# A change to a kernel

A Trainium2 kernel in Tile for eight cores. Each change is traced through the code before it is run; then its result is given, and at the end why.

## The inputs

From the reference program:

~~~python
kernel_name = 'mk_audio_tower_d1_tok_audfeat1024_r4_880198'
~~~

The reference program's inputs, by name, type and shape, before any split over the cores:

~~~text
x: bfloat16 [8, 750, 256]
L0_tok_conv_w: bfloat16 [256, 256, 2]
L0_tok_conv_b: bfloat16 [256]
L0_tok_ln_gamma: bfloat16 [256]
L0_tok_ln_beta: bfloat16 [256]
L0_attn_W_qkv: bfloat16 [256, 3072]
L0_attn_W_out: bfloat16 [1024, 256]
L0_ffn_router_w: bfloat16 [256, 8]
L0_ffn_router_b: bfloat16 [8]
L0_ffn_w1: bfloat16 [8, 256, 2048]
L0_ffn_b1: bfloat16 [8, 2048]
L0_ffn_w2: bfloat16 [8, 1024, 256]
L0_ffn_b2: bfloat16 [8, 256]
~~~

## The kernel

This version passes the check below.

~~~python
from contextlib import ExitStack
import concourse.bass as bass
from concourse import mybir
from concourse.libnrt import PhysicalAddress, get_dma_mask_from_physical, logical_to_physical_core_id
BF = mybir.dt.bfloat16
F32 = mybir.dt.float32
F16 = mybir.dt.float16
I32 = mybir.dt.int32
ALU = mybir.AluOpType
ACT = mybir.ActivationFunctionType
EngineType = mybir.EngineType
AX = mybir.AxisListType
P = 125
NT = 3
T = 375
NE = 8
CAP = 128
EPS = 1e-5
WORST = CAP
OFF = [0, 0, 375]
def input_shard_spec():
    return {"x": (("core_a", "core_b", "hbm"), None, None)}
def kernel(tc, ins, outs):
    nc = tc.nc
    out = outs[0]
    x = ins["x"]
    with (
        tc.sbuf_pool(name="const", bufs=1) as cp,
        tc.sbuf_pool(name="work", bufs=2) as wp,
        tc.psum_pool(name="psm", bufs=4) as pm,
    ):
        es = ExitStack()
        pb = es.enter_context(tc.psum_pool(name="psb", bufs=2))
        ap_ = es.enter_context(tc.sbuf_pool(name="early", bufs=1))
        def mm_tile(shape, dtype=F32):
            return pm.tile(shape, dtype, name="mm", tag="mm")
        onesf = cp.tile([128, 128], BF, name="onesf")
        nc.vector.memset(onesf[:], 1.0)
        ident = cp.tile([128, 128], BF, name="ident")
        nc.gpsimd.affine_select(
            out=ident[:], in_=onesf[:], pattern=[[-1, 128]], compare_op=ALU.is_equal, fill=0.0, base=0,
            channel_multiplier=1,
        )
        half = cp.tile([128, 128], BF, name="half")
        nc.vector.tensor_scalar(out=half[:], in0=ident[:], scalar1=0.5, scalar2=None, op0=ALU.mult)
        neghalf = cp.tile([128, 1], F32, name="neghalf")
        nc.vector.memset(neghalf[:], -0.5)
        wsrc = cp.tile([128, 512], BF, name="wsrc")
        nc.vector.memset(wsrc[:], 0.0)
        def keep_warm(n, cols=512):
            for _ in range(n):
                w = pm.tile([128, 512], F32, name="mm", tag="mm")
                nc.tensor.matmul(w[:, 0:cols], lhsT=wsrc[:, 0:128], rhs=wsrc[:, 0:cols], start=True, stop=True)
        warm_act = cp.tile([1, 1], F32, name="warm_act")
        nc.vector.memset(warm_act[:], 0.0)
        nc.scalar.activation(out=warm_act[:], in_=warm_act[:], func=ACT.Exp)
        rows = cp.tile([128, 768], BF, name="rows")
        nc.vector.memset(rows[:], 0.0)
        xv = x[0, :, :].flatten().rearrange("(c p f) -> p c f", c=NT, p=P)
        x_sb = ap_.tile([P, NT, 512], BF, name="x_sb")
        cw_sb = ap_.tile([128, 2, 512], BF, name="cw_sb")
        nc.sync.dma_start(
            out=cw_sb[:],
            in_=ins["L0_tok_conv_w"][:, :, :].flatten().rearrange("(c p f) -> p c f", c=2, p=128),
        )
        nc.sync.dma_start(out=x_sb[:, 0, :], in_=xv[:, 0, :])
        nc.sync.dma_start(out=x_sb[:, 1:3, :], in_=xv[:, 1:3, :])
        nc.sync.dma_start(out=rows[0:1, 0:256], in_=ins["L0_tok_conv_b"][None, :])
        nc.sync.dma_start(out=rows[0:1, 256:512], in_=ins["L0_tok_ln_gamma"][None, :])
        nc.sync.dma_start(out=rows[0:1, 512:768], in_=ins["L0_tok_ln_beta"][None, :])
        wqkv = ap_.tile([128, 2, 3072], BF, name="wqkv")
        wqv = ins["L0_attn_W_qkv"].rearrange("(k p) f -> p k f", p=128)
        for s3 in (0, 1, 2):
            nc.sync.dma_start(out=wqkv[:, :, s3 * 1024:(s3 + 1) * 1024], in_=wqv[:, :, s3 * 1024:(s3 + 1) * 1024])
        rbp = cp.tile([128, 1, NE], BF, name="rbp")
        nc.gpsimd.memset(rbp[:], 0.0)
        nc.gpsimd.dma_start(out=rbp[0:1, 0, :], in_=ins["L0_ffn_router_b"][None, :])
        wout = cp.tile([128, 8, 256], BF, name="wout")
        nc.sync.dma_start(out=wout[:], in_=ins["L0_attn_W_out"].rearrange("(k p) f -> p k f", p=128))
        rw = cp.tile([128, 2, 8], BF, name="rw")
        nc.sync.dma_start(out=rw[:], in_=ins["L0_ffn_router_w"].rearrange("(k p) f -> p k f", p=128))
        b1s = cp.tile([8, 2048], BF, name="b1s")
        nc.sync.dma_start(out=b1s[:], in_=ins["L0_ffn_b1"][:, :])
        b2s = cp.tile([8, 256], BF, name="b2s")
        nc.sync.dma_start(out=b2s[:], in_=ins["L0_ffn_b2"][:, :])
        w1 = cp.tile([128, NE, 2, 2048], BF, name="w1")
        w2 = cp.tile([128, NE, 8, 256], BF, name="w2")
        for e in range(NE):
            nc.sync.dma_start(
                out=w1[:, e, :, :], in_=ins["L0_ffn_w1"][e, :, :].rearrange("(k p) f -> p k f", p=128)
            )
            nc.sync.dma_start(
                out=w2[:, e, :, :], in_=ins["L0_ffn_w2"][e, :, :].rearrange("(k p) f -> p k f", p=128)
            )
        ut = cp.tile([128, 128], BF, name="ut")
        nc.gpsimd.affine_select(
            out=ut[:], in_=onesf[:], pattern=[[1, 128]], compare_op=ALU.is_gt, fill=0.0, base=0,
            channel_multiplier=-1,
        )
        iota = cp.tile([128, NE * CAP], F16, name="iota")
        nc.gpsimd.iota(iota[:], pattern=[[1, NE * CAP]], base=0, channel_multiplier=0,
                       allow_small_or_imprecise_dtypes=True)
        iem8 = cp.tile([128, NE], F32, name="iem8")
        nc.gpsimd.iota(iem8[:], pattern=[[1, NE]], base=-8, channel_multiplier=0,
                       allow_small_or_imprecise_dtypes=True)
        eoff = cp.tile([128, NT, NE], BF, name="eoff")
        nc.gpsimd.memset(eoff[:], 0.0)
        nc.gpsimd.iota(eoff[0:1, :, :], pattern=[[0, NT], [CAP, NE]], base=0, channel_multiplier=0,
                       allow_small_or_imprecise_dtypes=True)
        pidx = cp.tile([128, NE], F32, name="pidx")
        nc.gpsimd.iota(pidx[:], pattern=[[CAP, NE]], base=0, channel_multiplier=1,
                       allow_small_or_imprecise_dtypes=True)
        identh = cp.tile([128, 128], F16, name="identh")
        nc.gpsimd.tensor_copy(identh[:], ident[:])
        cwt = ap_.tile([128, 2, 2, 256], BF, name="cwt")
        xt = ap_.tile([128, NT, 4, P], BF, name="xt")
        def x_transpose(c):
            tp = mm_tile([128, 4, 128], BF)
            for q in range(4):
                nc.tensor.transpose(tp[:, q, 0:P], x_sb[:, c, q * 128:(q + 1) * 128], ident[0:P, 0:P])
            (nc.scalar.copy if c else nc.vector.tensor_copy)(xt[:, c, :, :], tp[:, :, 0:P])
        cbig = pb.tile([P, 2, 512], F32, name="cbig", tag="big")
        cbig2 = pb.tile([P, 2, 512], F32, name="cbig", tag="big")
        cps = [cbig[:, 0, 0:256], cbig2[:, 0, 0:256], mm_tile([P, 256])[:]]
        def conv(c):
            ps = cps[c]
            for k in range(2):
                for ih in range(2):
                    q = k * 2 + ih
                    nc.tensor.matmul(ps, lhsT=xt[:, c, q, :], rhs=cwt[:, k, ih, :], start=(q == 0), stop=False,
                                     skip_group_check=(q != 0))
                    nc.tensor.matmul(ps[:, ih * 128:(ih + 1) * 128], lhsT=xt[:, c, q, :], rhs=half[:],
                                     start=False, stop=False, skip_group_check=True)
            nc.tensor.matmul(ps, lhsT=onesf[:, 0:P], rhs=rows[:, 0:256], start=False, stop=True)
        with tc.manual_schedule(engines={EngineType.PE}):
            keep_warm(4)
            keep_warm(1, 256)
            cwv = cw_sb[:].rearrange("p c (i k) -> p c k i", k=2)
            for k in range(2):
                tp = mm_tile([128, 2, 256], BF)
                for ih in range(2):
                    for oc in range(2):
                        nc.tensor.transpose(
                            tp[:, ih, oc * 128:(oc + 1) * 128], cwv[:, oc, k, ih * 128:(ih + 1) * 128], ident[:]
                        )
                (nc.vector.tensor_copy if k else nc.scalar.copy)(cwt[:, k, :, :], tp[:])
            gb = cp.tile([128, 512], F32, name="gb")
            g_ps = mm_tile([128, 512])
            x_transpose(0)
            keep_warm(1)
            keep_warm(1, 256)
            x_transpose(1)
            conv(0)
            nc.tensor.matmul(g_ps[:], lhsT=onesf[:], rhs=rows[:, 256:768], start=True, stop=True)
            nc.scalar.copy(gb[:], g_ps[:])
            conv(1)
            x_transpose(2)
            conv(2)
            keep_warm(13)
        class LN:
            def __init__(self, src):
                self.src = src
            def stats(self):
                self.st = wp.tile([P, nc.vector.BN_STATS_DIM], F32, name="st", bufs=4)
                nc.vector.bn_stats(out=self.st[:], in_=self.src)
            def aggr(self, pool_eps=True):
                mv = wp.tile([P, nc.vector.BN_AGGR_DIM], F32, name="mv", bufs=6)
                nc.vector.bn_aggr(out=mv[:], in_=self.st[:])
                rstd = wp.tile([P, 1], F32, name="rstd", bufs=6)
                (nc.gpsimd if pool_eps else nc.vector).tensor_scalar(
                    out=rstd[:], in0=mv[:, 1:2], scalar1=EPS, scalar2=None, op0=ALU.add)
                self.pow = nc.gpsimd.tensor_tensor(out=rstd[:], in0=rstd[:], in1=neghalf[0:P, :], op=ALU.pow)
                self.mu, self.rstd = mv[:, 0:1], rstd[:]
            def apply(self, dst):
                nc.vector.tensor_scalar(out=dst, in0=self.src, scalar1=self.mu, scalar2=self.rstd,
                                        op0=ALU.subtract, op1=ALU.mult)
            def apply_act(self, dst):
                nb = wp.tile([P, 1], F32, name="nb", bufs=3)
                nc.gpsimd.tensor_scalar(out=nb[:], in0=self.mu, scalar1=self.rstd, scalar2=-1.0,
                                        op0=ALU.mult, op1=ALU.mult)
                nc.scalar.activation(out=dst, in_=self.src, func=ACT.Identity, bias=nb[:], scale=self.rstd)
        def transpose_to(dstT, src, c):
            tp = mm_tile([128, 2, 128], BF)
            for k in range(2):
                nc.tensor.transpose(tp[:, k, 0:P], src[0:P, c, k * 128:(k + 1) * 128], ident[0:P, 0:P])
            nc.scalar.copy(dstT[:, :, c * P:(c + 1) * P], tp[:, :, 0:P])
        h = cp.tile([P, NT, 256], F32, name="h")
        n1 = ap_.tile([P, NT, 256], BF, name="n1")
        nT = ap_.tile([128, 2, T], BF, name="nT")
        la = [LN(cps[c]) for c in range(NT)]
        lb = [LN(h[:, c, :]) for c in range(NT)]
        t1s = [wp.tile([P, 256], F32, name="t1", bufs=3) for c in range(NT)]
        def ln_t(c):
            nc.vector.scalar_tensor_tensor(out=t1s[c][:], in0=cps[c], scalar=la[c].mu, in1=gb[0:P, 0:256],
                                           op0=ALU.subtract, op1=ALU.mult)
        def ln_h(c):
            nc.vector.scalar_tensor_tensor(out=h[:, c, :], in0=t1s[c][:], scalar=la[c].rstd,
                                           in1=gb[0:P, 256:512], op0=ALU.mult, op1=ALU.add)
        vaug = cp.tile([P, NT, 16, 65], BF, name="vaug")
        nc.gpsimd.memset(vaug[:, :, :, 64:65], 1.0)
        qk = cp.tile([128, 2, 8, T], BF, name="qk")
        def qk_proj(hp):
            for s in range(2):
                ps = mm_tile([128, T])
                for k in range(2):
                    col = s * 1024 + hp * 128
                    nc.tensor.matmul(ps[:], lhsT=wqkv[:, k, col:col + 128], rhs=nT[:, k, :], start=(k == 0),
                                     stop=(k == 1))
                (nc.scalar.copy if s == 0 else nc.vector.tensor_copy)(qk[:, s, hp, :], ps[:])
        def v_proj(c, half_):
            ps = mm_tile([P, 512])
            for k in range(2):
                col = 2048 + half_ * 512
                nc.tensor.matmul(ps[:], lhsT=nT[:, k, c * P:(c + 1) * P], rhs=wqkv[:, k, col:col + 512],
                                 start=(k == 0), stop=(k == 1))
            (nc.scalar.copy if half_ == 0 else nc.vector.tensor_copy)(
                vaug[:, c, half_ * 8:(half_ + 1) * 8, 0:64], ps[:].rearrange("p (h d) -> p h d", d=64))
        with tc.manual_schedule(engines={EngineType.DVE, EngineType.Pool, EngineType.PE}):
            la[0].stats()
            la[0].aggr(False)
            ln_t(0)
            la[1].stats()
            la[1].aggr()
            ln_h(0)
            ln_t(1)
            lb[0].stats()
            lb[0].aggr(False)
            la[2].stats()
            la[2].aggr()
            ln_h(1)
            ln_t(2)
            lb[1].stats()
            lb[0].apply_act(n1[:, 0, :])
            transpose_to(nT, n1, 0)
            lb[1].aggr(False)
            ln_h(2)
            lb[2].stats()
            lb[2].aggr(False)
            lb[1].apply(n1[:, 1, :])
            v_proj(0, 0)
            transpose_to(nT, n1, 1)
            lb[2].apply(n1[:, 2, :])
            v_proj(0, 1)
            transpose_to(nT, n1, 2)
            v_proj(1, 0)
            qk_proj(0)
            v_proj(1, 1)
            hhi = ap_.tile([P, NT, 256], BF, name="hhi")
            hlo = ap_.tile([P, NT, 256], BF, name="hlo")
            for c in range(NT):
                nc.gpsimd.tensor_copy(hhi[:, c, :], h[:, c, :])
                nc.gpsimd.tensor_tensor(out=hlo[:, c, :], in0=h[:, c, :], in1=hhi[:, c, :], op=ALU.subtract)
        O = ap_.tile([P, NT, 1024], BF, name="O")
        OT = cp.tile([128, 8, T], BF, name="OT")
        rall = cp.tile([P, 8, 2, 3, 1], F32, name="rall")
        pts = {}
        pta = [ap_.tile([P, 2, 512], BF, name=f"pta{i}") for i in range(3)]
        ptb = [ap_.tile([P, 2, 256], BF, name=f"ptb{i}") for i in range(3)]
        for a_, b_ in zip(pta, ptb):
            nc.gpsimd.memset(a_[:, :, 500:512], 0.0)
            nc.gpsimd.memset(b_[:, :, 250:256], 0.0)
        def qk_block(dst, hp, j):
            lo = j * P
            for hh in range(2):
                b = hh * 64
                nc.tensor.matmul(dst[:, hh, :], lhsT=qk[b:b + 64, 1, hp, lo:lo + P], rhs=qk[b:b + 64, 0, hp, lo:T],
                                 start=True, stop=True)
        def mask(blk):
            nc.gpsimd.affine_select(out=blk, in_=blk, pattern=[[0, 2], [1, P]], compare_op=ALU.is_ge, fill=0.0,
                                    base=0, channel_multiplier=-1)
        def scores_02(hp):
            pt = pts[hp][0]
            sc = pb.tile([P, 2, 512], F32, name="sc", tag="big")
            qk_block(sc[:, :, 0:375], hp, 0)
            qk_block(sc[:, :, 375:500], hp, 2)
            nc.scalar.activation(out=pt[:, :, 0:500], in_=sc[:, :, 0:500], func=ACT.Exp, scale=0.125)
            mask(pt[:, :, 0:P])
            mask(pt[:, :, 375:375 + P])
        def scores_1(hp):
            pts[hp] = pta[hp % 3], ptb[hp % 3]
            pt1 = pts[hp][1]
            sc = pb.tile([P, 2, 512], F32, name="sc", tag="big")
            qk_block(sc[:, :, 0:250], hp, 1)
            nc.scalar.activation(out=pt1[:, :, 0:250], in_=sc[:, :, 0:250], func=ACT.Exp, scale=0.125)
            mask(pt1[:, :, 0:P])
        def attend(hp):
            pt, pt1 = pts.pop(hp)
            av = mm_tile([128, 2, 3, 65])
            for hh in range(2):
                for i in range(3):
                    for j in range(i + 1):
                        o = OFF[j] + (i - j) * P
                        nc.tensor.matmul(av[:, hh, i, :], lhsT=(pt1 if j == 1 else pt)[:, hh, o:o + 128], rhs=vaug[:, j, hp * 2 + hh, :],
                                         start=(j == 0), stop=(j == i))
            r = rall[:, hp, :, :, :]
            nc.vector.reciprocal(r, av[0:P, :, :, 64:65])
            nc.vector.tensor_tensor(
                out=O[:, :, hp * 128:(hp + 1) * 128].rearrange("p i (h d) -> p h i d", h=2),
                in0=av[0:P, :, :, 0:64], in1=r.to_broadcast([P, 2, 3, 64]), op=ALU.mult,
            )
        def o_transpose(hp, src, act=False):
            tp = mm_tile([128, 3, 128], BF)
            for i in range(3):
                nc.tensor.transpose(tp[:, i, 0:P], src[0:P, i, hp * 128:(hp + 1) * 128], ident[0:P, 0:P])
            (nc.scalar.copy if act else nc.vector.tensor_copy)(OT[:, hp, :].rearrange("p (i t) -> p i t", i=3), tp[:, :, 0:P])
        h2 = cp.tile([P, NT, 256], F32, name="h2")
        n2 = cp.tile([128, NT, 256], BF, name="n2")
        nc.gpsimd.memset(n2[:], 0.0)
        slot = cp.tile([128, NT, 1], F32, name="slot")
        nc.gpsimd.memset(slot[:], -1.0)
        n2T = cp.tile([128, 2, T], BF, name="n2T")
        b1T = cp.tile([128, 16, NE], F32, name="b1T")
        wps = []
        def b1_transpose():
            tp = mm_tile([128, 16, 16], BF)
            for m in range(16):
                nc.tensor.transpose(tp[:, m, 0:8], b1s[:, m * 128:(m + 1) * 128], ident[0:8, 0:8])
            nc.vector.tensor_copy(b1T[:], tp[:, :, 0:8])
        def out_proj(c, hps_, first=False):
            if first:
                nc.tensor.matmul(wps[c], lhsT=ident[0:P, 0:P], rhs=hhi[:, c, :], start=True, stop=False)
                nc.tensor.matmul(wps[c], lhsT=ident[0:P, 0:P], rhs=hlo[:, c, :], start=False, stop=False)
            for hp in hps_:
                nc.tensor.matmul(wps[c], lhsT=OT[:, hp, c * P:(c + 1) * P], rhs=wout[:, hp, :], start=False,
                                 stop=(hp == 7))
        with tc.manual_schedule(engines={EngineType.PE}):
            scores_1(0)
            scores_02(0)
            qk_proj(1)
            v_proj(2, 0)
            v_proj(2, 1)
            qk_proj(2)
            for hp in range(7):
                scores_1(hp + 1)
                scores_02(hp + 1)
                if hp < 5:
                    qk_proj(hp + 3)
                if hp == 6:
                    scr = cp.tile([1, 1], F32, name="scr")
                    nc.scalar.activation(out=scr[:], in_=pts[7][0][0:1, 0, 490:491], func=ACT.Sigmoid)
                attend(hp)
                if hp:
                    o_transpose(hp - 1, O)
                if hp == 5:
                    b1_transpose()
            wob = pb.tile([P, 2, 512], F32, name="wob", tag="big")
            wob2 = pb.tile([P, 2, 512], F32, name="wob", tag="big")
            wps += [wob[:, 0, 0:256], wob2[:, 0, 0:256], mm_tile([P, 256])[:]]
            out_proj(0, range(6), True)
            attend(7)
            o_transpose(6, O, True)
            out_proj(1, range(6), True)
            o_transpose(7, O)
            out_proj(0, (6,))
            out_proj(1, (6,))
            out_proj(2, (), True)
            out_proj(0, (7,))
            out_proj(1, (7,))
            out_proj(2, range(8))
            lc = [LN(wps[c]) for c in range(NT)]
            with tc.manual_schedule(engines={EngineType.DVE, EngineType.Activation}):
                for c in range(NT):
                    lc[c].stats()
                    lc[c].aggr(False)
                    nc.scalar.copy(h2[:, c, :], wps[c])
                    lc[c].src = h2[:, c, :]
                es.close()
                lp_ = es.enter_context(tc.sbuf_pool(name="late", bufs=1, reuse_waits="tile"))
                pl = es.enter_context(tc.psum_pool(name="psl", bufs=1, reuse_waits="tile"))
                hgs = [pl.tile([128, 4, CAP], F32, name=f"hg{i}") for i in range(2)]
                has = [pl.tile([128, 4, CAP], F32, name=f"ha{i}") for i in range(2)]
                keep_warm(2)
                for t_ in hgs + has:
                    nc.tensor.matmul(t_[:].rearrange("p a b -> p (a b)"), lhsT=wsrc[:, 0:128], rhs=wsrc[:], start=True,
                                     stop=True)
                for c in range(NT):
                    lc[c].apply(n2[0:P, c, :])
                    transpose_to(n2T, n2, c)
                    if c < 2:
                        keep_warm(1)
            lg = mm_tile([P, NT, NE])
            for c in range(NT):
                nc.tensor.matmul(lg[:, c, :], lhsT=onesf[:, 0:P], rhs=rbp[:, 0, :], start=True, stop=False)
                for k in range(2):
                    nc.tensor.matmul(lg[:, c, :], lhsT=n2T[:, k, c * P:(c + 1) * P], rhs=rw[:, k, :], start=False,
                                     stop=(k == 1))
            keep_warm(3)
        okm = cp.tile([P, 48], F32, name="okm")
        rflat = rall[:].rearrange("p a b c d -> p (a b c d)")
        nc.gpsimd.tensor_scalar(out=okm[:], in0=rflat, scalar1=1e-25, scalar2=None, op0=ALU.is_ge)
        okm2 = cp.tile([P, 48], F32, name="okm2")
        nc.gpsimd.tensor_scalar(out=okm2[:], in0=rflat, scalar1=1e25, scalar2=None, op0=ALU.is_le)
        nc.gpsimd.tensor_tensor(out=okm[:], in0=okm[:], in1=okm2[:], op=ALU.mult)
        bad = cp.tile([P, 1], F32, name="bad")
        nc.vector.tensor_reduce(out=bad[:], in_=okm[:], axis=AX.X, op=ALU.min)
        badb = cp.tile([P, 1], BF, name="badb")
        nc.gpsimd.tensor_scalar(out=badb[:], in0=bad[:], scalar1=-512.0, scalar2=512.0, op0=ALU.mult, op1=ALU.add)
        oh = cp.tile([P, NT, NE], BF, name="oh")
        i8 = iem8[0:P, None, :].to_broadcast([P, NT, NE])
        def top1(lg):
            mx = wp.tile([P, NT, 1], F32, name="mx")
            nc.vector.tensor_reduce(out=mx[:], in_=lg[:], axis=AX.X, op=ALU.max)
            ge = wp.tile([P, NT, NE], F32, name="ge")
            nc.vector.tensor_tensor(out=ge[:], in0=lg[:], in1=mx[:].to_broadcast([P, NT, NE]), op=ALU.is_ge)
            nc.vector.tensor_tensor(out=ge[:], in0=ge[:], in1=i8, op=ALU.mult)
            idx = wp.tile([P, NT, 1], F32, name="idx")
            nc.vector.tensor_reduce(out=idx[:], in_=ge[:], axis=AX.X, op=ALU.min)
            nc.vector.tensor_tensor(out=oh[:], in0=i8, in1=idx[:].to_broadcast([P, NT, NE]), op=ALU.is_equal)
        top1(lg)
        cum = mm_tile([P, NT, NE])
        with tc.manual_schedule(engines={EngineType.PE}):
            nc.tensor.matmul(cum[:], lhsT=onesf[:, 0:P], rhs=eoff[:], start=True, stop=False)
            nc.tensor.matmul(cum[:, 1:3, :], lhsT=onesf[0:P, 0:P], rhs=oh[:, 0:2, :], start=False, stop=False,
                             skip_group_check=True)
            nc.tensor.matmul(cum[:, 2, :], lhsT=onesf[0:P, 0:P], rhs=oh[:, 0, :], start=False, stop=False,
                             skip_group_check=True)
            nc.tensor.matmul(cum[:], lhsT=ut[0:P, 0:P], rhs=oh[:], start=False, stop=True)
        rk = cp.tile([P, NT, NE], F32, name="rk")
        nc.vector.tensor_tensor(out=rk[:], in0=cum[:], in1=oh[:], op=ALU.mult)
        nc.vector.tensor_reduce(out=slot[0:P, :, :], in_=rk[:], axis=AX.X, op=ALU.add)
        cnt = mm_tile([1, NE])
        for c in range(NT):
            nc.tensor.matmul(cnt[:], lhsT=onesf[0:P, 0:1], rhs=oh[:, c, :], start=(c == 0), stop=False)
        nc.tensor.matmul(cnt[:], lhsT=onesf[0:P, 0:1], rhs=badb[:].to_broadcast([P, NE]), start=False, stop=True)
        worst = lp_.tile([1, 1], I32, name="worst")
        cnt_i = lp_.tile([1, NE], I32, name="cnt_i")
        nc.vector.tensor_scalar(out=cnt_i[:], in0=cnt[:], scalar1=1.0, scalar2=float(CAP), op0=ALU.max, op1=ALU.min)
        nc.vector.tensor_reduce(out=worst[:], in_=cnt[:], axis=AX.X, op=ALU.max)
        regs = [nc.tensor.alloc_register(name=f"cnt{e}") for e in range(NE)]
        one_r = nc.tensor.alloc_register(name="one")
        nc.tensor.reg_mov(one_r, 1)
        sreg = [nc.tensor.shape_register(e) for e in range(NE)]
        eng = nc.scalar
        rr = [eng.alloc_register(name=f"acnt{e}") for e in range(NE)]
        one = eng.alloc_register(name="aone")
        eng.reg_mov(one, 1)
        asr = [eng.shape_register(e) for e in range(NE)]
        for g in range(2):
            gs = slice(g * 4, g * 4 + 4)
            nc.tensor.load(regs[gs], cnt_i[0:1, gs])
            nc.tensor.move_shape(sreg[gs], [[(one_r, r), (one_r, one_r), (one_r, one_r), (one_r, one_r)]
                                            for r in regs[gs]])
            eng.load(rr[gs], cnt_i[0:1, gs])
            eng.move_shape(asr[gs], [[(one, r), (one, one), (one, one), (one, one)] for r in rr[gs]])
        perm = lp_.tile([128, NT, NE * CAP], BF, name="perm")
        xg = lp_.tile([128, 2, NE * CAP], BF, name="xg")
        pieces = ((0, 2), (2, 5), (5, 8))
        for e0, e1 in pieces:
            cs = slice(e0 * CAP, e1 * CAP)
            for c in range(NT):
                nc.vector.tensor_scalar(out=perm[:, c, cs], in0=iota[:, cs], scalar1=slot[:, c, :], scalar2=None,
                                        op0=ALU.is_equal)
        def gather(i):
            e0, e1 = pieces[i]
            for k in range(2):
                ps = hgs[k] if i == 0 else has[k] if i == 1 else mm_tile([128, 4, CAP])
                if i == 2:
                    nc.tensor.matmul(ps[:].rearrange("p a b -> p (a b)"), lhsT=wsrc[:, 0:128], rhs=wsrc[:], start=True,
                                     stop=True)
                for e in range(e0, e1):
                    for c in range(NT):
                        nc.tensor.matmul(ps[:, e - e0, :].shape_from_register(sreg[e]),
                                         lhsT=n2[:, c, k * 128:(k + 1) * 128],
                                         rhs=perm[:, c, e * CAP:(e + 1) * CAP].shape_from_register(sreg[e]),
                                         start=(c == 0), stop=(c == NT - 1))
                (nc.vector.tensor_copy if k else nc.scalar.copy)(
                    xg[:, k, e0 * CAP:e1 * CAP], ps[:, 0:e1 - e0, :].rearrange("p a b -> p (a b)"))
        permT = lp_.tile([128, NE, T], BF, name="permT")
        ohT = lp_.tile([8, NT, P], BF, name="ohT")
        slot16 = lp_.tile([P, NT, 1], F16, name="slot16")
        slotb = lp_.tile([128, T], F16, name="slotb")
        nc.vector.tensor_copy(slot16[:], slot[0:P, :, :])
        def perm_transposed():
            ps = mm_tile([128, T])
            for c in range(NT):
                nc.tensor.matmul(ps[:, c * P:(c + 1) * P], lhsT=slot16[:, c, :].to_broadcast([P, 128]),
                                 rhs=identh[0:P, 0:P], start=True, stop=True)
            nc.scalar.copy(slotb[:], ps[:])
            for e in range(NE):
                nc.gpsimd.tensor_scalar(out=permT[:, e, :], in0=slotb[:], scalar1=pidx[:, e:e + 1], scalar2=None,
                                        op0=ALU.is_equal)
        def oh_transpose():
            tp = mm_tile([8, NT, 128], BF)
            for c in range(NT):
                nc.tensor.transpose(tp[:, c, 0:P], oh[:, c, :], ident[0:P, 0:P])
            nc.vector.tensor_copy(ohT[:], tp[:, :, 0:P])
        ths = [lp_.tile([128, 4, CAP], F32, name=f"th{i}") for i in range(2)]
        with tc.issue_after(lc[2].pow.ins):
            for t_ in ths:
                nc.gpsimd.memset(t_[:], 0.0)
        Y = lp_.tile([128, NE, 256], BF, name="Y")
        every = lp_.tile([P, NT, 8, 256], BF, name="every")
        fin = lp_.tile([P, NT, 256], BF, name="fin")
        zs = {}
        def up(e, hf):
            if hf == 0:
                zs[e] = wp.tile([128, 8, CAP], BF, name="z")
            z, hg, ha, th = zs[e], hgs[hf], has[hf], ths[hf]
            rhs = [xg[:, k, e * CAP:(e + 1) * CAP].shape_from_register(sreg[e]) for k in range(2)]
            for ag, hps in ((1, hg), (0, ha)):
                for m in range(4):
                    col = ag * 1024 + (hf * 4 + m) * 128
                    dst = hps[:, m, :].shape_from_register(sreg[e])
                    for k in range(2):
                        nc.tensor.matmul(dst, lhsT=w1[:, e, k, col:col + 128], rhs=rhs[k], start=(k == 0),
                                         stop=(k == 1))
            for m in range(4):
                q = hf * 4 + m
                nc.scalar.activation(out=th[:, m, :].shape_from_register(asr[e]),
                                     in_=hg[:, m, :].shape_from_register(asr[e]), func=ACT.Sigmoid,
                                     bias=b1T[:, 8 + q, e:e + 1])
                nc.vector.scalar_tensor_tensor(out=z[:, q, :], in0=ha[:, m, :], scalar=b1T[:, q, e:e + 1],
                                               in1=th[:, m, :], op0=ALU.add, op1=ALU.mult)
        def down(e):
            yps = mm_tile([128, 256])
            z = zs.pop(e)
            for m in range(8):
                nc.tensor.matmul(yps[:], lhsT=z[:, m, :], rhs=w2[:, e, m, :], start=(m == 0), stop=(m == 7))
            nc.scalar.copy(Y[:, e, :], yps[:])
        def combine(e):
            for c in range(NT):
                nc.tensor.matmul(fps[c][:], lhsT=permT[:, e, c * P:(c + 1) * P], rhs=Y[:, e, :], start=False,
                                 stop=(e == NE - 1))
        with tc.manual_schedule(engines={EngineType.PE}):
            keep_warm(2)
            for i in range(3):
                gather(i)
            for e in range(NE + 2):
                if e < NE:
                    up(e, 0)
                if 2 <= e < NE:
                    combine(e - 2)
                if e < NE:
                    up(e, 1)
                if e == 0:
                    perm_transposed()
                    oh_transpose()
                if e == 1:
                    fps = []
                    for c in range(NT):
                        ps = mm_tile([P, 256])
                        nc.tensor.matmul(ps[:], lhsT=ohT[:, c, :], rhs=b2s[:], start=True, stop=False)
                        fps.append(ps)
                if 1 <= e <= NE:
                    down(e - 1)
                if e >= NE:
                    combine(e - 2)
            for c in range(NT):
                nc.vector.tensor_tensor(out=fin[:, c, :], in0=fps[c][:], in1=h2[:, c, :], op=ALU.add)
        def guarded_attention(O_):
            for hp in range(8):
                for hh in range(2):
                    b, hd = hh * 64, hp * 2 + hh
                    for i in range(NT):
                        W = (i + 1) * P
                        ps = mm_tile([P, T])
                        nc.tensor.matmul(ps[:, 0:W], lhsT=qk[b:b + 64, 0, hp, i * P:W], rhs=qk[b:b + 64, 1, hp, 0:W],
                                         start=True, stop=True)
                        sc = wp.tile([P, T], F32, name="gsc")
                        nc.scalar.mul(sc[:, 0:W], ps[:, 0:W], 0.125)
                        nc.gpsimd.affine_select(out=sc[:, i * P:W], in_=sc[:, i * P:W], pattern=[[-1, P]],
                                                compare_op=ALU.is_ge, fill=-1e30, base=0, channel_multiplier=1)
                        nm = wp.tile([P, 1], F32, name="gnm")
                        nc.vector.tensor_reduce(out=nm[:], in_=sc[:, 0:W], axis=AX.X, op=ALU.max)
                        nc.vector.tensor_scalar(out=nm[:], in0=nm[:], scalar1=-1.0, scalar2=None, op0=ALU.mult)
                        sm = wp.tile([P, 1], F32, name="gsm")
                        pr = wp.tile([P, T], BF, name="gpr")
                        nc.scalar.activation(out=pr[:, 0:W], in_=sc[:, 0:W], func=ACT.Exp, bias=nm[:])
                        tp = mm_tile([128, NT, 128], BF)
                        for j in range(i + 1):
                            nc.tensor.transpose(tp[0:P, j, 0:P], pr[:, j * P:(j + 1) * P], ident[0:P, 0:P])
                        prT = wp.tile([P, NT, P], BF, name="gprT")
                        nc.scalar.copy(prT[:, 0:i + 1, :], tp[0:P, 0:i + 1, 0:P])
                        av = mm_tile([P, 65])
                        for j in range(i + 1):
                            nc.tensor.matmul(av[:], lhsT=prT[:, j, :], rhs=vaug[:, j, hd, :], start=(j == 0),
                                             stop=(j == i))
                        nc.vector.reciprocal(sm[:], av[:, 64:65])
                        nc.vector.tensor_scalar(out=O_[0:P, i, hd * 64:(hd + 1) * 64], in0=av[:, 0:64], scalar1=sm[:],
                                                scalar2=None, op0=ALU.mult)
                o_transpose(hp, O_)
        def general(fin):
            guarded_attention(perm)
            lgs = wp.tile([P, NT, NE], F32, name="glg")
            for c in range(NT):
                ps = mm_tile([P, 256])
                for hp in range(8):
                    nc.tensor.matmul(ps[:], lhsT=OT[:, hp, c * P:(c + 1) * P], rhs=wout[:, hp, :], start=(hp == 0),
                                     stop=(hp == 7))
                nc.vector.tensor_tensor(out=h2[:, c, :], in0=ps[:], in1=h[:, c, :], op=ALU.add)
                ln = LN(h2[:, c, :])
                ln.stats()
                ln.aggr()
                ln.apply(n2[0:P, c, :])
                transpose_to(n2T, n2, c)
                ps = mm_tile([P, NE])
                nc.tensor.matmul(ps[:], lhsT=onesf[:, 0:P], rhs=rbp[:, 0, :], start=True, stop=False)
                for k in range(2):
                    nc.tensor.matmul(ps[:], lhsT=n2T[:, k, c * P:(c + 1) * P], rhs=rw[:, k, :], start=False,
                                     stop=(k == 1))
                nc.vector.tensor_copy(lgs[:, c, :], ps[:])
            top1(lgs)
            ohf = wp.tile([P, NT, NE], F32, name="goh")
            nc.vector.tensor_copy(ohf[:], oh[:])
            z = permT
            for e in range(NE):
                for m in range(8):
                    pa, pg = mm_tile([128, T]), mm_tile([128, T])
                    for ps, col in ((pg, 1024 + m * 128), (pa, m * 128)):
                        for k in range(2):
                            nc.tensor.matmul(ps[:], lhsT=w1[:, e, k, col:col + 128], rhs=n2T[:, k, :], start=(k == 0),
                                             stop=(k == 1))
                    sg = wp.tile([128, T], F32, name="gsg")
                    nc.scalar.activation(out=sg[:], in_=pg[:], func=ACT.Sigmoid, bias=b1T[:, 8 + m, e:e + 1])
                    nc.vector.scalar_tensor_tensor(out=z[:, m, :], in0=pa[:], scalar=b1T[:, m, e:e + 1], in1=sg[:],
                                                   op0=ALU.add, op1=ALU.mult)
                for c in range(NT):
                    ps = mm_tile([P, 256])
                    nc.tensor.matmul(ps[:], lhsT=ident[0:8, e:e + 1].to_broadcast([8, P]), rhs=b2s[:], start=True,
                                     stop=False)
                    for m in range(8):
                        nc.tensor.matmul(ps[:], lhsT=z[:, m, c * P:(c + 1) * P], rhs=w2[:, e, m, :], start=False,
                                         stop=(m == 7))
                    nc.vector.scalar_tensor_tensor(out=h2[:, c, :], in0=ps[:], scalar=ohf[:, c, e:e + 1],
                                                   in1=h2[:, c, :], op0=ALU.mult, op1=ALU.add)
            for c in range(NT):
                nc.gpsimd.tensor_copy(fin[:, c, :], h2[:, c, :])
        wv = nc.values_load(worst[0:1, 0:1], min_val=0, max_val=1 << 20,
                            skip_runtime_bounds_check_because="only compared, never an address")
        with tc.If(wv > WORST, preferred_fallthrough_block=False):
            general(fin)
        ov = out.rearrange("r (c p) d -> p c r d", p=P)
        with tc.collective(replica_groups=[list(range(8))], shared_outs=[every[:]], sems=NT) as cc:
            for arm in tc.SwitchCoreId([EngineType.Pool, EngineType.SP], n=128):
                me = arm.pa.phys
                base = arm.logical - arm.logical % 8
                rank = arm.logical % 8
                if rank:
                    dst = logical_to_physical_core_id(base)
                    pa = PhysicalAddress.from_phys(dst, node_id=arm.node_id_4)
                    for c in range(NT):
                        cc.remote_dma(
                            every[:, c, rank, :], fin[:, c, :], remote_sem=cc.sems[c], pid=pa.pnc,
                            routing_id=pa.rid, dma_engine_mask=get_dma_mask_from_physical(me, dst),
                        )
                else:
                    cc.wait_entry_barrier(synchronizes=[every[:]])
                    nc.sync.dma_start(out=ov[:, :, 0, :], in_=fin[:])
                    for c in range(NT):
                        inc = 0
                        for r in range(1, 8):
                            m = get_dma_mask_from_physical(logical_to_physical_core_id(base + r), me)
                            inc += bin(m).count("1")
                        cc.wait_inc(cc.sems[c], inc, acquire=[every[:, c, 1:8, :]])
                        nc.sync.dma_start(out=ov[:, c, 1:8, :], in_=every[:, c, 1:8, :])
        es.close()
~~~

## The check

Each version is built for the chip and then run in the instruction-level simulator with its race detector on. The run must end, and the outputs must be finite and agree with the reference within bounds. A version can fail by a data race, a semaphore race, a deadlock, NaN or inf, wrong values, a read of memory that it has not written, or a refusal by the build. The simulator fills memory that was never written with NaN and refuses most reads of bytes that still belong to an earlier tile. Tile gives a tile its slot at its first write; tiles of one tag take their slots in the order in which the code first writes them, while other ready work may be reordered; a deadlock over slots is found when the kernel is built.

## Change 1, to the kernel above

~~~diff
--- before.py
+++ after.py
@@ -79,8 +79,9 @@
         nc.sync.dma_start(out=wout[:], in_=ins["L0_attn_W_out"].rearrange("(k p) f -> p k f", p=128))
         rw = cp.tile([128, 2, 8], BF, name="rw")
         nc.sync.dma_start(out=rw[:], in_=ins["L0_ffn_router_w"].rearrange("(k p) f -> p k f", p=128))
-        b1s = cp.tile([8, 2048], BF, name="b1s")
-        nc.sync.dma_start(out=b1s[:], in_=ins["L0_ffn_b1"][:, :])
+        b1s = cp.tile([128, 2048], BF, name="b1s")
+        nc.gpsimd.memset(b1s[:], 0.0)
+        nc.sync.dma_start(out=b1s[0:8, :], in_=ins["L0_ffn_b1"][:, :])
         b2s = cp.tile([8, 256], BF, name="b2s")
         nc.sync.dma_start(out=b2s[:], in_=ins["L0_ffn_b2"][:, :])
         w1 = cp.tile([128, NE, 2, 2048], BF, name="w1")
@@ -314,7 +315,7 @@
         def b1_transpose():
             tp = mm_tile([128, 16, 16], BF)
             for m in range(16):
-                nc.tensor.transpose(tp[:, m, 0:8], b1s[:, m * 128:(m + 1) * 128], ident[0:8, 0:8])
+                nc.tensor.transpose(tp[:, m, 0:8], b1s[0:8, m * 128:(m + 1) * 128], ident[0:8, 0:8])
             nc.vector.tensor_copy(b1T[:], tp[:, :, 0:8])
         def out_proj(c, hps_, first=False):
             if first:
@@ -358,12 +359,23 @@
             out_proj(1, (7,))
             out_proj(2, range(8))
             lc = [LN(wps[c]) for c in range(NT)]
+            mv2 = cp.tile([P, NT, nc.vector.BN_AGGR_DIM], F32, name="mv2")
+            rs2 = cp.tile([P, NT], F32, name="rs2")
+            def rstd2(lo, hi):
+                nc.vector.tensor_scalar(out=rs2[:, lo:hi], in0=mv2[:, lo:hi, 1], scalar1=EPS, scalar2=None, op0=ALU.add)
+                return nc.gpsimd.tensor_tensor(out=rs2[:, lo:hi], in0=rs2[:, lo:hi],
+                                               in1=neghalf[0:P, :].to_broadcast([P, hi - lo]), op=ALU.pow)
             with tc.manual_schedule(engines={EngineType.DVE, EngineType.Activation}):
+                lc[0].stats()
+                lc[1].stats()
                 for c in range(NT):
-                    lc[c].stats()
-                    lc[c].aggr(False)
+                    if c == 2:
+                        lc[c].stats()
+                    nc.vector.bn_aggr(out=mv2[:, c, :], in_=lc[c].st[:])
                     nc.scalar.copy(h2[:, c, :], wps[c])
-                    lc[c].src = h2[:, c, :]
+                    lc[c].src, lc[c].mu, lc[c].rstd = h2[:, c, :], mv2[:, c, 0:1], rs2[:, c:c + 1]
+                    if c:
+                        last_pow = rstd2(*((0, 2) if c == 1 else (2, 3)))
                 es.close()
                 lp_ = es.enter_context(tc.sbuf_pool(name="late", bufs=1, reuse_waits="tile"))
                 pl = es.enter_context(tc.psum_pool(name="psl", bufs=1, reuse_waits="tile"))
@@ -376,8 +388,6 @@
                 for c in range(NT):
                     lc[c].apply(n2[0:P, c, :])
                     transpose_to(n2T, n2, c)
-                    if c < 2:
-                        keep_warm(1)
             lg = mm_tile([P, NT, NE])
             for c in range(NT):
                 nc.tensor.matmul(lg[:, c, :], lhsT=onesf[:, 0:P], rhs=rbp[:, 0, :], start=True, stop=False)
@@ -385,6 +395,7 @@
                     nc.tensor.matmul(lg[:, c, :], lhsT=n2T[:, k, c * P:(c + 1) * P], rhs=rw[:, k, :], start=False,
                                      stop=(k == 1))
             keep_warm(3)
+            keep_warm(1, 384)
         okm = cp.tile([P, 48], F32, name="okm")
         rflat = rall[:].rearrange("p a b c d -> p (a b c d)")
         nc.gpsimd.tensor_scalar(out=okm[:], in0=rflat, scalar1=1e-25, scalar2=None, op0=ALU.is_ge)
@@ -435,6 +446,10 @@
         one = eng.alloc_register(name="aone")
         eng.reg_mov(one, 1)
         asr = [eng.shape_register(e) for e in range(NE)]
+        asr2 = [eng.shape_register(NE + e) for e in range(NE)]
+        two, capr = eng.alloc_register(name="atwo"), eng.alloc_register(name="acap")
+        eng.reg_mov(two, 2)
+        eng.reg_mov(capr, CAP)
         for g in range(2):
             gs = slice(g * 4, g * 4 + 4)
             nc.tensor.load(regs[gs], cnt_i[0:1, gs])
@@ -442,6 +457,7 @@
                                             for r in regs[gs]])
             eng.load(rr[gs], cnt_i[0:1, gs])
             eng.move_shape(asr[gs], [[(one, r), (one, one), (one, one), (one, one)] for r in rr[gs]])
+            eng.move_shape(asr2[gs], [[(one, r), (capr, two), (one, one), (one, one)] for r in rr[gs]])
         perm = lp_.tile([128, NT, NE * CAP], BF, name="perm")
         xg = lp_.tile([128, 2, NE * CAP], BF, name="xg")
         pieces = ((0, 2), (2, 5), (5, 8))
@@ -454,16 +470,13 @@
             e0, e1 = pieces[i]
             for k in range(2):
                 ps = hgs[k] if i == 0 else has[k] if i == 1 else mm_tile([128, 4, CAP])
-                if i == 2:
-                    nc.tensor.matmul(ps[:].rearrange("p a b -> p (a b)"), lhsT=wsrc[:, 0:128], rhs=wsrc[:], start=True,
-                                     stop=True)
                 for e in range(e0, e1):
                     for c in range(NT):
                         nc.tensor.matmul(ps[:, e - e0, :].shape_from_register(sreg[e]),
                                          lhsT=n2[:, c, k * 128:(k + 1) * 128],
                                          rhs=perm[:, c, e * CAP:(e + 1) * CAP].shape_from_register(sreg[e]),
                                          start=(c == 0), stop=(c == NT - 1))
-                (nc.vector.tensor_copy if k else nc.scalar.copy)(
+                (nc.vector.tensor_copy if k and i else nc.scalar.copy)(
                     xg[:, k, e0 * CAP:e1 * CAP], ps[:, 0:e1 - e0, :].rearrange("p a b -> p (a b)"))
         permT = lp_.tile([128, NE, T], BF, name="permT")
         ohT = lp_.tile([8, NT, P], BF, name="ohT")
@@ -485,68 +498,92 @@
                 nc.tensor.transpose(tp[:, c, 0:P], oh[:, c, :], ident[0:P, 0:P])
             nc.vector.tensor_copy(ohT[:], tp[:, :, 0:P])
         ths = [lp_.tile([128, 4, CAP], F32, name=f"th{i}") for i in range(2)]
-        with tc.issue_after(lc[2].pow.ins):
+        with tc.issue_after(last_pow.ins):
             for t_ in ths:
                 nc.gpsimd.memset(t_[:], 0.0)
-        Y = lp_.tile([128, NE, 256], BF, name="Y")
         every = lp_.tile([P, NT, 8, 256], BF, name="every")
         fin = lp_.tile([P, NT, 256], BF, name="fin")
-        zs = {}
+        eoh = lp_.tile([128, NE, CAP], BF, name="eoh")
+        yT = [lp_.tile([128, 2, CAP], BF, name=f"yT{i}") for i in range(2)]
+        Y = [lp_.tile([128, 256], BF, name=f"Y{i}") for i in range(3)]
+        with tc.issue_after(last_pow.ins):
+            nc.gpsimd.memset(eoh[:], 1.0)
+            nc.gpsimd.affine_select(out=eoh[:], in_=eoh[:], pattern=[[-1, NE], [0, CAP]], compare_op=ALU.is_equal,
+                                    fill=0.0, base=0, channel_multiplier=1)
+            for t_ in yT:
+                nc.gpsimd.memset(t_[:], 0.0)
+        zs, Ys = {}, {}
         def up(e, hf):
             if hf == 0:
                 zs[e] = wp.tile([128, 8, CAP], BF, name="z")
             z, hg, ha, th = zs[e], hgs[hf], has[hf], ths[hf]
             rhs = [xg[:, k, e * CAP:(e + 1) * CAP].shape_from_register(sreg[e]) for k in range(2)]
+            oner = eoh[:, e, :].shape_from_register(sreg[e])
             for ag, hps in ((1, hg), (0, ha)):
                 for m in range(4):
                     col = ag * 1024 + (hf * 4 + m) * 128
                     dst = hps[:, m, :].shape_from_register(sreg[e])
                     for k in range(2):
                         nc.tensor.matmul(dst, lhsT=w1[:, e, k, col:col + 128], rhs=rhs[k], start=(k == 0),
-                                         stop=(k == 1))
+                                         stop=(k == 1 and ag == 1))
+                    if ag == 0:
+                        nc.tensor.matmul(dst, lhsT=b1s[:, col:col + 128], rhs=oner, start=False, stop=True)
             for m in range(4):
-                q = hf * 4 + m
                 nc.scalar.activation(out=th[:, m, :].shape_from_register(asr[e]),
                                      in_=hg[:, m, :].shape_from_register(asr[e]), func=ACT.Sigmoid,
-                                     bias=b1T[:, 8 + q, e:e + 1])
-                nc.vector.scalar_tensor_tensor(out=z[:, q, :], in0=ha[:, m, :], scalar=b1T[:, q, e:e + 1],
-                                               in1=th[:, m, :], op0=ALU.add, op1=ALU.mult)
+                                     bias=b1T[:, 8 + hf * 4 + m, e:e + 1])
+            nc.vector.tensor_tensor(out=z[:, hf * 4:hf * 4 + 4, :], in0=ha[:], in1=th[:], op=ALU.mult)
         def down(e):
-            yps = mm_tile([128, 256])
+            yps = mm_tile([128, 2, CAP])
             z = zs.pop(e)
-            for m in range(8):
-                nc.tensor.matmul(yps[:], lhsT=z[:, m, :], rhs=w2[:, e, m, :], start=(m == 0), stop=(m == 7))
-            nc.scalar.copy(Y[:, e, :], yps[:])
+            for d in range(2):
+                for m in range(8):
+                    nc.tensor.matmul(yps[:, d, :].shape_from_register(sreg[e]),
+                                     lhsT=w2[:, e, m, d * 128:(d + 1) * 128],
+                                     rhs=z[:, m, :].shape_from_register(sreg[e]), start=(m == 0), stop=(m == 7))
+            nc.scalar.activation(out=yT[e % 2][:].shape_from_register(asr2[e]),
+                                 in_=yps[:].shape_from_register(asr2[e]), func=ACT.Identity)
+        def to_rows(e):
+            ps = mm_tile([128, 2, 128], BF)
+            for d in range(2):
+                nc.tensor.transpose(ps[:, d, :], yT[e % 2][:, d, :], ident[:])
+            nc.vector.tensor_copy(Y[e % 3][:], ps[:].rearrange("p a b -> p (a b)"))
         def combine(e):
             for c in range(NT):
-                nc.tensor.matmul(fps[c][:], lhsT=permT[:, e, c * P:(c + 1) * P], rhs=Y[:, e, :], start=False,
-                                 stop=(e == NE - 1))
+                nc.tensor.matmul(fps[c], lhsT=permT[:, e, c * P:(c + 1) * P], rhs=Y[e % 3][:], start=False,
+                                 stop=(e == NE - 1), skip_group_check=True)
         with tc.manual_schedule(engines={EngineType.PE}):
-            keep_warm(2)
-            for i in range(3):
-                gather(i)
-            for e in range(NE + 2):
-                if e < NE:
-                    up(e, 0)
-                if 2 <= e < NE:
-                    combine(e - 2)
-                if e < NE:
-                    up(e, 1)
+            gather(0)
+            gather(1)
+            for e in range(NE):
+                up(e, 0)
+                if e == 0:
+                    gather(2)
+                if e >= 2:
+                    to_rows(e - 2)
+                up(e, 1)
                 if e == 0:
                     perm_transposed()
                     oh_transpose()
                 if e == 1:
-                    fps = []
+                    f01, f2 = mm_tile([P, 2, 256]), mm_tile([P, 256])
+                    fps = [f01[:, 0, :], f01[:, 1, :], f2[:]]
+                    nc.tensor.matmul(f01[:].rearrange("p a b -> p (a b)"), lhsT=wsrc[:, 0:P], rhs=wsrc[:], start=True,
+                                     stop=False)
                     for c in range(NT):
-                        ps = mm_tile([P, 256])
-                        nc.tensor.matmul(ps[:], lhsT=ohT[:, c, :], rhs=b2s[:], start=True, stop=False)
-                        fps.append(ps)
-                if 1 <= e <= NE:
+                        nc.tensor.matmul(fps[c], lhsT=ohT[:, c, :], rhs=b2s[:], start=(c == 2), stop=False,
+                                         skip_group_check=(c < 2))
+                if e >= 1:
                     down(e - 1)
-                if e >= NE:
+                if e >= 2:
                     combine(e - 2)
-            for c in range(NT):
-                nc.vector.tensor_tensor(out=fin[:, c, :], in0=fps[c][:], in1=h2[:, c, :], op=ALU.add)
+            to_rows(NE - 2)
+            down(NE - 1)
+            combine(NE - 2)
+            to_rows(NE - 1)
+            combine(NE - 1)
+            for c in range(NT):
+                nc.vector.tensor_tensor(out=fin[:, c, :], in0=fps[c], in1=h2[:, c, :], op=ALU.add)
         def guarded_attention(O_):
             for hp in range(8):
                 for hh in range(2):
~~~

### Trace

1. The hunks in order.
 - `b1s` grows from 8 to 128 partitions, with a gpsimd memset before the DMA to rows 0:8.
 - `b1_transpose` reads `b1s[0:8, ...]`.
 - The second LayerNorm uses `mv2`, `rs2` and `rstd2`.
 - Two `keep_warm(1)` calls go from the transposes; one `keep_warm(1, 384)` arrives later.
 - ACT gains `asr2`, eight shape registers, plus registers `two` and `capr`.
 - `gather` loses the zero matmul for `i == 2` and one copy changes engine.
 - `Y` becomes three tiles; `eoh` and two `yT` tiles appear.
 - `up` adds b1 by matmul and uses one multiply per half.
 - `down` yields a transposed result in `mm`; `to_rows` transposes it back.
 - `fps` becomes two `mm` tiles; the PE order changes.

2. `b1s`: the memset covers all 128 rows and the DMA then overwrites rows 0:8. Tile tracks that write-after-write, and readers follow both. The bytes per partition stay at 4096. In `up`, `lhsT=b1s[:, col:col + 128]` contracts over 128 rows with `oner`, so rows 8 to 127 must be finite: the memset makes them zero.

3. `eoh`: it is filled with 1.0, then kept where partition minus e equals 0. For e = 5 only row 5 is one, so the matmul adds `b1[5, col..]` to every live column. For `ag == 0` the columns are 0 to 1023, matching the old `b1T[:, q, e]` with q = 0..7. The gate half keeps `b1T[:, 8 + ...]`. The group is k=0 start, k=1 no stop, bias stop. The values close.

4. LayerNorm: `lc[0].stats()`, `lc[1].stats()`, then c=0 aggregates into `mv2[:, 0, :]`; c=1 aggregates and calls `rstd2(0, 2)`; c=2 computes stats, aggregates and calls `rstd2(2, 3)`. Each variance column is written before its read. `st` has four buffers for three uses. `apply` reads `rs2[:, c:c + 1]` after the pow, and `last_pow` is the c=2 instruction, an existing Pool one. No PSUM is read by Pool. `stats` reads `wps[c]` before `src` is switched to `h2`. This closes.

5. Space: the late pool loses `Y` (4096 bytes per partition) and gains `eoh` 2048, `yT` 1024 and three `Y` of 512, which is 4608. It grows by 512 to about 40 KB. It reuses the room of the early pool, whose tiles (`wqkv` 12288, `O` 6144, `pta` 6144, `ptb` 3072 and the rest) come to about 44 KB. `mv2` and `rs2` are under 100 bytes. The peak is hardly moved.

6. `gather`, first trips. For i=0, `hgs[k]` was wholly written by the zero matmuls `for t_ in hgs + has:`, so the copy of `ps[:, 0:2, :]` meets only written bytes. For i=1, `has[k]` likewise, columns 0:384. For i=2, `ps` is `mm_tile([128, 4, CAP])`, a fresh tile of tag `mm` in a slot used many times before.

7. What writes that tile now? The removed lines wrote all 512 columns with `rhs=wsrc[:]`. What is left is `ps[:, e - e0, :].shape_from_register(sreg[e])` for e = 5, 6, 7. `sreg[e]` holds a row of `r` elements, where `r` is `cnt_i[e]`, the token count clipped to 1..128. With 375 tokens over eight experts the mean is 47; three experts each at 128 would need 384 tokens, more than exist. So at least one of the blocks has unwritten columns, whatever the routing. With 47 tokens, columns 47 to 127 of that block are not written.

8. What reads it? `xg[:, k, e0 * CAP:e1 * CAP], ps[:, 0:e1 - e0, :]...` copies static columns 0:384, full CAP per expert. Does the read stay within the live columns? No shape register is on either operand of that copy. Could another write fill the rest? `keep_warm(1, 384)` writes a separate `w` tile; its bytes belong to that tile even if the slot is the same. `start=True` does not help: the Trainium skill's PSUM page says the flag clears has_written bits and not data. So the ScalarE copy at k=0 (and the VectorE copy at k=1) reads bytes still owned by an earlier `mm` tile. The check states that the simulator refuses this.

9. Would the stale data matter on the chip? `up` reads `xg` through `sreg[e]`, so the junk columns are never multiplied, and the result would probably stay right. The refusal concerns the copy itself and does not depend on later use.

10. `up` and `z`: `z` takes full `ha[:]` and `th[:]`. `ha` was zeroed and later only partly overwritten, in the same tile; `th` was memset. Both inputs are owned and finite. `ha` in PSUM and `th` in SBUF keep to one PSUM input. This closes.

11. `down`: `yps` is written by count per d and read with `asr2`, whose dims are (1, r) and (128, 2). That addresses columns 0..r-1 of each 128-column block, exactly those written. The d=1 group starts after the d=0 group is complete, so clearing the bank's bits does no harm. `yT` is memset and written in the same pattern, so `to_rows` reads only owned bytes; stale columns meet zeros in `permT`. Here the live-column care that `gather(2)` lacks is present.

12. The order: e=1 runs `down(0)`; e=2 runs `to_rows(0)`, `down(1)`, `combine(0)`; e=7 runs `to_rows(5)`, `down(6)`, `combine(5)`; the tail does `to_rows(6)`, `down(7)`, `combine(6)`, `to_rows(7)`, `combine(7)`. `yT[e % 2]` is read before its rewrite, and `Y[e % 3]` likewise. `f01` and `f2` hold two of four `mm` slots, leaving two for `yps` and `to_rows`. No cycle of slots shows. `f01` is zeroed over the whole bank first, and c=0 and c=1 accumulate without a further start; `f2` starts by itself.

13. Forecast: the one certain fault is the copy of `gather(2)`, which reads columns beyond the token counts of a fresh `mm` tile, since the covering zero matmul is gone. It comes before any output and does not hang on the schedule. The number of ACT shape registers is a small unknown on which the Trainium skill does not say. The expected failure is a read of another tile's data.

Verdict before the run: it reads memory that it has not written, or goes out of bounds (chance of passing: 6 in 100).

### Result

The version read memory that it had not written, or went out of bounds.

~~~text
concourse.bass_interp.WorkerFailure: Worker process crashed during simulation: 1 (exit code 1), 2 (exit code 1), 3 (exit code 1), 4 (exit code 1), 5 (exit code 1), 6 (exit code 1), 7 (exit code 1), 8 (exit code 1)
Worker 1 raised RuntimeError: Attempt to read data for psum tensor mm_1023 (id: 107) accessed memory that's potentially conflicting with
- mm_872 (line 52, id: 103)
(The other workers' errors are in this exception's `raised`, and on stderr.)
~~~

## Trying a fix

Steps 7 and 8 found it. mm_1023 (id 107) is gather(2)'s k=0 tile; mm_872 (id 103, line 52) is a keep_warm tile four mm tiles earlier. Removing the covering zero matmul set it off. One zero write per k owns all columns; the copy needs no registers.

~~~diff
--- before.py
+++ after.py
@@ -471,4 +471,7 @@
             for k in range(2):
                 ps = hgs[k] if i == 0 else has[k] if i == 1 else mm_tile([128, 4, CAP])
+                if i == 2:
+                    nc.tensor.matmul(ps[:].rearrange("p a b -> p (a b)"), lhsT=wsrc[:, 0:128], rhs=wsrc[:], start=True,
+                                     stop=True)
                 for e in range(e0, e1):
                     for c in range(NT):
~~~

Both fresh tiles of gather(2) are now written over all 512 columns before the counted matmuls, so the static copies of columns 0:384 meet only owned, finite data. No tile is added and the build has already passed. The risk left is behind the first fault: the counted read of yps, which has no covering write, must touch exactly the columns written, and the shared bank of f01 must keep its sums. Chance of passing: 85 in 100.

The patched version stopped with an error in the simulator.

~~~text
concourse.bass_interp.WorkerFailure: Worker process crashed during simulation: 1 (exit code 1), 2 (exit code 1), 3 (exit code 1), 4 (exit code 1), 5 (exit code 1), 6 (exit code 1), 7 (exit code 1), 8 (exit code 1)
Worker 1 raised RuntimeError: Attempt to read from psum tensor mm_1141 but that data is in the middle of an accumulation group.
(The other workers' errors are in this exception's `raised`, and on stderr.)
~~~

### A second try, on top of the first

The run shows the first fault gone; another that it hid now shows. Counting tiles and instructions on from gather(2)'s mm_1023, the covering matmuls included, makes mm_1141 the tile f01. Its group opens unskipped over all 512 columns. Every later matmul on it covers 256 columns with skip_group_check=True, combine(NE - 1)'s stops included, so the additions into fin read an open group. Likely a skipped stop, or one over half the region, closes nothing. The new combine line set this off. conv and cum show the printed pattern that works: skipped parts without a stop, then an unskipped stop over the opened region. Adding zero over f01 supplies that without splitting the shared tile. f2 has the same slip in its skipped stop, and gets its unskipped combine back.

~~~diff
--- before.py
+++ after.py
@@ -555,5 +555,5 @@
             for c in range(NT):
                 nc.tensor.matmul(fps[c], lhsT=permT[:, e, c * P:(c + 1) * P], rhs=Y[e % 3][:], start=False,
-                                 stop=(e == NE - 1), skip_group_check=True)
+                                 stop=(c == 2 and e == NE - 1), skip_group_check=(c < 2))
         with tc.manual_schedule(engines={EngineType.PE}):
             gather(0)
@@ -586,4 +586,6 @@
             to_rows(NE - 1)
             combine(NE - 1)
+            nc.tensor.matmul(f01[:].rearrange("p a b -> p (a b)"), lhsT=wsrc[:, 0:P], rhs=wsrc[:], start=False,
+                             stop=True)
             for c in range(NT):
                 nc.vector.tensor_tensor(out=fin[:, c, :], in0=fps[c], in1=h2[:, c, :], op=ALU.add)
~~~

f01 now closes over exactly the 512 columns it was opened on, before its first reader, and the closing product is zero, so the sums stay. f2 opens and closes unskipped over its own 256 columns. No tile is added. The earlier run reached the reads of f01, near the end, so the yps reads have passed. What remains is the output transfer and the numerical comparison. Chance of passing: 90 in 100.

The patched version passed the check.

The run confirms both zero writes and f01's closing product together; the patched version was not run on a chip. The patch cures: `gather(2)`'s tiles own every column they copy, and f01's group ends before `fin` reads it. It gives up the change's removal of the `i == 2` matmuls and adds one PE product. That `f2` needed its unskipped stop is not proven, since no run tested that hunk alone.

## Why change 1 failed

Two rules decide the case. By the check, most reads, this copy's among them, may not touch bytes that still belong to an earlier tile. The `i == 2` matmul with `rhs=wsrc[:]` had kept `gather(2)` within it. While `badb` is zero, experts 5, 6 and 7 cannot all reach 128 tokens.

By the second message, PSUM data may not be read while its accumulation group is open. Before the change each `fps` tile opened and closed with unskipped matmuls over its own 256 columns. Joining two of them under one 512-column start, with every later matmul on `f01` marked `skip_group_check=True`, left no unskipped stop. Whether the skip flag or the half width kept the group open was not tested apart.

On the first fault only the checker objects: `up` reads `xg` through `sreg[e]`, so the stale columns are copied but never multiplied. On the second, the Trainium skill's PSUM page says that the stop flag, `last_mm`, has no observable effect on hardware.

The trace in hindsight. Steps 7 and 8 decided the first fault: the count-limited writes against the static 384-column copy. Step 7 is too wide in "the token count clipped to 1..128" and "whatever the routing": `cnt` also adds `badb`, 0 or 512 per row, so one bad row lifts every count to 128 and fills the blocks. The crash agrees with good rows.

Step 12 follows the starts on `f01` and `f2` but not their stops, so the second fault was missed; step 13's "the one certain fault" was one of two. Step 11 bore out: the patched version passed with the counted `yps` reads as they were. Step 5's size for `mv2` rests on `BN_AGGR_DIM`, which is not printed. That simulation began settles step 12's slot doubt and step 13's shape-register doubt at the build.

To carry over. When a change drops a full-tile write ahead of register-shaped matmuls, compare the columns those matmuls write with the columns the following copy reads from that same tile. When it merges accumulators into one tile, follow the stop as well as the start, and see that the group is closed before its first reader. The form that passed here is an unskipped stop over the region on which the group was opened.
